# A change to a kernel

A Trainium2 kernel in raw Bass for eight cores. Each change is traced through the code before it is run; then its result is given, and at the end why.

## The inputs

From the reference program:

~~~python
kernel_name = 'mk_recurrent_d1_jaxref_2048_e7dc9e'
def setup_inputs(seed: int = 0):
    np.random.seed(seed)
    _w = jnp.asarray
    def _L0_attn_setup():
        import jax, jax.numpy as jnp
        import numpy as np
        import math
        DIM = 2048
        NUM_HEADS = 32
        HEAD_DIM = DIM // NUM_HEADS
        SEQ_LEN = 2048
        BATCH = 2
        ROPE_BASE = 10000.0
        def apply_rope(inputs, positions):
            head_dim = inputs.shape[-1]
            fraction = 2.0 * jnp.arange(head_dim // 2, dtype=inputs.dtype) / head_dim
            timescale = ROPE_BASE ** fraction
            sinusoid = positions[:, None] / timescale[None, None, :]
            sinusoid = sinusoid[..., None]
            sin = jnp.sin(sinusoid)
            cos = jnp.cos(sinusoid)
            first, second = jnp.split(inputs, 2, axis=-1)
            return jnp.concatenate([first * cos - second * sin, second * cos + first * sin], axis=-1)
        key = jax.random.key(seed)
        ks = jax.random.split(key, 9)
        s = 0.02
        inp = {'x': jax.random.normal(ks[0], (BATCH, SEQ_LEN, DIM), dtype=jnp.float32), 'wq_w': jax.random.normal(ks[1], (DIM, DIM), dtype=jnp.float32) * s, 'wq_b': jnp.zeros((DIM,), dtype=jnp.float32), 'wk_w': jax.random.normal(ks[2], (DIM, DIM), dtype=jnp.float32) * s, 'wk_b': jnp.zeros((DIM,), dtype=jnp.float32), 'wv_w': jax.random.normal(ks[3], (DIM, DIM), dtype=jnp.float32) * s, 'wv_b': jnp.zeros((DIM,), dtype=jnp.float32), 'wo_w': jax.random.normal(ks[4], (DIM, DIM), dtype=jnp.float32) * s, 'wo_b': jnp.zeros((DIM,), dtype=jnp.float32)}
        return inp
    _L0_attn_in = _L0_attn_setup()
    def _L0_ffn_setup():
        import jax, jax.numpy as jnp
        import numpy as np
        EPS = 1e-08
        def _quantize(w):
            gamma = jnp.mean(jnp.abs(w))
            return jnp.clip(jnp.round(w / (gamma + EPS)), -1.0, 1.0)
        def _bitlinear(x, w):
            return jnp.matmul(x, _quantize(w).T)
        key = jax.random.key(seed)
        k1, k2, k3, k4 = jax.random.split(key, 4)
        d, h = (2048, 5632)
        x = jax.random.normal(k1, (4, 2048, d), dtype=jnp.float32)
        w1 = jax.random.normal(k2, (h, d), dtype=jnp.float32)
        w2 = jax.random.normal(k3, (h, d), dtype=jnp.float32)
        w3 = jax.random.normal(k4, (d, h), dtype=jnp.float32)
        return {'x': x, 'w1': w1, 'w2': w2, 'w3': w3}
    _L0_ffn_in = _L0_ffn_setup()
    _d = {
        "L0_attn_x": _L0_attn_in["x"],
        "L0_attn_wq_w": _L0_attn_in["wq_w"],
        "L0_attn_wq_b": _L0_attn_in["wq_b"],
        "L0_attn_wk_w": _L0_attn_in["wk_w"],
        "L0_attn_wk_b": _L0_attn_in["wk_b"],
        "L0_attn_wv_w": _L0_attn_in["wv_w"],
        "L0_attn_wv_b": _L0_attn_in["wv_b"],
        "L0_attn_wo_w": _L0_attn_in["wo_w"],
        "L0_attn_wo_b": _L0_attn_in["wo_b"],
        "L0_ffn_w1": _L0_ffn_in["w1"],
        "L0_ffn_w2": _L0_ffn_in["w2"],
        "L0_ffn_w3": _L0_ffn_in["w3"],
    }
    _x0 = _d["L0_attn_x"]
    _d["L0_attn_x"] = jax.random.normal(jax.random.fold_in(jax.random.key(seed), 1), (8, 2048, 2048), dtype=_x0.dtype)
    del _x0
    return _d
~~~

## The kernel

This version passes the check below. Parts that the changes do not touch are left out, as marked.

~~~python
import contextlib
import numpy as np
import ml_dtypes
import concourse.bass as bass
import concourse.mybir as mybir
from concourse.bass_utils import run_bass_kernel_spmd
F32 = mybir.dt.float32
BF16 = mybir.dt.bfloat16
FP8 = mybir.dt.float8e4
AF = mybir.ActivationFunctionType
ALU = mybir.AluOpType
AX = mybir.AxisListType
L, D, H, NH = 2048, 2048, 5632, 32
LT, DT, HT, NP = L // 128, D // 128, H // 128, NH // 2
SPP = 20
NS = NP * SPP
NG = 2 * HT * 2
STEP = [(qb, kt0, kt0 == 0, kt0 + 2 == 4 * qb + 4) for qb in range(4) for kt0 in range(0, 4 * qb + 4, 2)]
BLOCK_END = {}
for _p in range(NP):
    for _i, _s in enumerate(STEP):
        if _s[3]:
# ... lines 23 to 65 stand in the diff
for _r, (_kind, _p, _a) in enumerate(RING):
    if _kind in "qk" and len(_kind) == 1:
        PIECE[_kind, _p, _a] = len(PIECE)
ROTS = {s: [] for s in range(NS + 4)}
for _s in range(NS):
    for _r in ENDS[_s]:
        if RING[_r][0] in ("q", "k"):
            ROTS[_s + 2].append(RING[_r])
GAM = {}
for _s in range(NS):
    if (_s // SPP) % 4 and _s % SPP not in (9, 13, 16, 17) and len(GAM) < NG:
        GAM[_s] = len(GAM)
assert len(GAM) == NG
# ... lines 79 to 98 left out
def build_nc():
    nc = bass.Bass("TRN2", target_bir_lowering=False, detect_race_conditions=False)
    def ext(name, sh, dt=F32):
        return nc.dram_tensor(name, sh, dt, kind="ExternalInput")
    def internal(name, sh, dt):
        return nc.dram_tensor(name, sh, dt, kind="Internal")
# ... lines 105 to 107 left out
    wo_in = ext("wo", [NP * 128, D])
    w1_in, w2_in = ext("w1", [HT * 128, DT * 128]), ext("w2", [HT * 128, DT * 128])
    w3_in = ext("w3", [HT * 128, D])
    bqk_in = ext("bqk", [128, 2 * NP])
    bv_in, bo_in = ext("bv", [1, D]), ext("bo", [1, D])
    rope_in = ext("rope", [NP * 128, 2 * L], BF16)
    cb_in = ext("cb", [128, 320], BF16)
    cf_in = ext("cf", [128, 256])
    out_t = nc.dram_tensor("out", [L, D], F32, kind="ExternalOutput")
    ctx_d = internal("ctx_d", [NP * 128, L], BF16)
    sum_d = internal("sum_d", [2, 2048], F32)
    rec_d = internal("rec_d", [2, 1024], F32)
    s_d = internal("s_d", [L, D], BF16)
    hid_d = internal("hid_d", [8 * 128, HT * 256], BF16)
    es = contextlib.ExitStack()
    def sem(name):
        return es.enter_context(nc.semaphore(name))
    def sems(name, n):
        return [sem(f"{name}{i}") for i in range(n)]
    def sb(name, sh, dt):
        return es.enter_context(nc.sbuf_tensor(name, sh, dt))
# ... lines 129 to 135 stand in the diff
    th = sb("th", [128, 3], F32)
    nth = sb("nth", [128, 3], F32)
    nmx = sb("nmx", [128, 2], F32)
    mx = sb("mx", [1, 4], F32)
    pr = sb("pr", [1, 2], F32)
    rt = sb("rt", [1, 2], F32)
# ... lines 142 to 148 stand in the diff
    TOP = nc.sbuf_top
    BASE = TOP - 204800
    def at(name, sh, dt, off):
        return nc.alloc_sbuf_tensor_at(name, sh, dt, offset=BASE + off)
    nc.sbuf_top = BASE
    XNT = at("XNT", [128, DT * L], BF16, 0)
    VB = [at(f"VB{i}", [128, LT * 512], BF16, 65536 + i * 16384) for i in range(2)]
    WV = at("WV", [128, DT * 512], BF16, 98304)
    WQK = [at(f"WQK{i}", [128, 2 * DT * 128], BF16, 114688 + i * 8192) for i in range(2)]
    RAW = at("RAW", [128, 2 * L], BF16, 131072)
    SWP = at("SWP", [128, L], BF16, 139264)
    ROT0 = at("ROT0", [128, 2 * L], BF16, 143360)
    CTXO = [at(f"CTXO{i}", [128, 512], BF16, 151552 + i * 1024) for i in range(2)]
# ... lines 162 to 169 stand in the diff
    SQ = [at(f"SQ{i}", [128, L], BF16, 196608 + i * 4096) for i in range(2)]
    XB = [at(f"XB{i}", [128, D], F32, o) for i, o in enumerate((81920, 90112, 155648, 163840, 180224))]
    XNB = [at(f"XNB{i}", [128, D], BF16, 172032 + i * 4096) for i in range(2)]
    LNJ = at("LNJ", [128, D], BF16, 151552)
    WO_PLACE = ([98304 + i * 4096 for i in range(4)] + [65536 + i * 4096 for i in range(4)]
                + [114688 + i * 4096 for i in range(4)] + [131072, 135168, 143360, 147456])
    WO = [at(f"WO{i}", [128, D], BF16, o) for i, o in enumerate(WO_PLACE)]
    BO = at("BO", [128, D], BF16, 139264)
    CTXL = [at(f"CTXL{i}", [128, NP * 256], BF16, o) for i, o in enumerate((188416, 81920, 90112))]
    SOUT = [at(f"SOUT{i}", [128, 1024], BF16, 196608 + i * 2048) for i in range(4)]
    W3R = at("W3R", [128, HT * D], FP8, 65536)
    WST = [at(f"WST{i}", [128, 2048], F32, 155648 + i * 8192) for i in range(3)]
    T8 = [at(f"T8_{i}", [128, 2 * DT * 128], FP8, 180224 + i * 4096) for i in range(2)]
    HIDS = [at(f"HIDS{i}", [128, 512], BF16, 188416 + i * 1024) for i in range(8)]
    SIG = [at(f"SIG{i}", [128, 512], BF16, 196608 + i * 1024) for i in range(4)]
    GJ = at("GJ", [128, 2048], BF16, 200704)
    HL = [at(f"HL{i}", [128, HT * 256], BF16, o) for i, o in enumerate((155648, 0, 22528))]
    XT = [at(f"XT{i}", [128, 1024], F32, 45056 + i * 4096) for i in range(4)]
    ST = [at(f"ST{i}", [128, 1024], BF16, 61440 + i * 2048) for i in range(2)]
    OT = [at(f"OT{i}", [128, 1024], F32, 180224 + i * 4096) for i in range(2)]
    GT = [at(f"GT{i}", [128, 1024], BF16, 196608 + i * 2048) for i in range(2)]
# ... lines 191 to 193 left out
    pT = banks([(f"pT{i}", [128, 1024], BF16) for i in range(4)])
    psA, psB, R0, R1, CX, SM = banks([("psA", [128, 1024], F32), ("psB", [128, 1024], F32),
                                      ("R0", [128, 512], F32), ("R1", [128, 512], F32),
                                      ("CX", [128, 512], F32), ("SM", [128, 512], F32)])
# ... lines 198 to 206 stand in the diff
    s_ctx, s_s, s_hid, s_out = sems("s_ctx", 4), sems("s_s", 4), sems("s_hid", 8), sems("s_out", 2)
    p_tr, p_ring, p_s, p_pv, p_o, p_th = (sem("p_tr"), sem("p_ring"), sem("p_s"), sem("p_pv"), sem("p_o"),
                                          sem("p_th"))
    p_x1, p_up, p_dn = sem("p_x1"), sem("p_up"), sem("p_dn")
    a_st, a_sum, a_std, a_exp, a_sig, a_g3, a_g = (sem("a_st"), sem("a_sum"), sem("a_std"), sem("a_exp"),
                                                   sem("a_sig"), sem("a_g3"), sem("a_g"))
    v_init, v_nm, v_rs, v_xn, v_xnt = sem("v_init"), sem("v_nm"), sem("v_rs"), sem("v_xn"), sem("v_xnt")
    v_ring, v_sq, v_rm, v_rot, v_pr = sem("v_ring"), sem("v_sq"), sem("v_rm"), sem("v_rot"), sem("v_pr")
    v_mask, v_zero, v_cev, v_sev, v_ra, v_rcp, v_scl = (sem("v_mask"), sem("v_zero"), sem("v_cev"),
                                                        sem("v_sev"), sem("v_ra"), sem("v_rcp"), sem("v_scl"))
    v_gam, v_gs, v_th, v_oev, v_qg, v_q = (sem("v_gam"), sem("v_gs"), sem("v_th"), sem("v_oev"), sem("v_qg"),
                                           sem("v_q"))
    v_up, v_gm, v_out = sem("v_up"), sem("v_gm"), sem("v_out")
    o_rt = sem("o_rt")
# ... lines 221 to 223 left out
    def sync_program(e):
        def load_x(t):
            e.dma_start(out=XB[t % 5][:, :], in_=x_in.ap()[t * 128:(t + 1) * 128, :]).then_inc(l_x[t % 5], 16)
        def swaps(kind, p, lb):
            n = PIECE[kind, p, lb]
            e.wait_ge(v_ring, USE[kind, p, lb] + 1)
            if n >= 4:
                e.wait_ge(v_rot, n - 3)
            c = (n % 4) * 512
            for q in range(4):
                src = (q ^ 1) * 32
                e.dma_start(out=SWP[q * 32:q * 32 + 32, c:c + 512],
                            in_=RAW[src:src + 32, rot_cols(kind, lb)]).then_inc(l_swp[n % 4], 16)
        def load_tab(p):
# ... lines 238 to 270 stand in the diff
                    e.wait_ge(v_scl, b)
                for h in range(2):
# ... lines 273 to 279 stand in the diff
                e.dma_start(out=ctx_d.ap()[p * 128:(p + 1) * 128, qb * 512:(qb + 1) * 512],
                            in_=CTXO[b % 2][:, :]).then_inc(s_ctx[qb], 16)
        def load_ctx(c):
            e.wait_ge(s_ctx[c // 2], 16 * NP)
            if c == 0:
                e.wait_ge(v_rot, 8 * NP)
            elif c < 3:
                e.wait_ge(p_pv, NS)
            else:
                e.wait_ge(p_o, 4 * (c - 2))
            e.dma_start(out=bass.AP(CTXL[c % 3], 0, [[NP * 256, 128], [256, NP], [1, 256]]),
                        in_=bass.AP(ctx_d, c * 256, [[L, 128], [128 * L, NP], [1, 256]])).then_inc(l_ctx[c % 3], 16)
        def load_stage(k):
# ... lines 293 to 298 left out
            src = {"w1": w1_in, "w2": w2_in, "g3": w3_in, "w3": w3_in}[what]
            e.dma_start(out=WST[k % 3][:, :], in_=src.ap()[j * 128:(j + 1) * 128, :]).then_inc(l_st[k % 3], 16)
        for t in range(5):
            load_x(t)
        for lt in range(LT):
            if lt + 5 < LT:
                e.wait_ge(v_xn, lt + 1)
                load_x(lt + 5)
            if lt in (6, 10, 14):
                swaps("q", 0, (lt - 6) // 4)
                swaps("k", 0, (lt - 6) // 4)
        swaps("q", 0, 3)
        swaps("k", 0, 3)
# ... lines 312 to 323 stand in the diff
            if s % SPP == SPP - 1 and s // SPP + 2 < NP:
                load_tab(s // SPP + 2)
            if s == NS - 1:
                load_ctx(0)
        for k in range(32):
            if k >= 1:
                block_steps(NS + k)
# ... lines 331 to 333 left out
            if k == 3:
                e.wait_ge(p_s, 2 * NS)
                load_stage(0)
                load_stage(1)
            if k == 9:
                e.wait_ge(v_scl, 4 * NP)
# ... lines 340 to 363 left out
        for n in range(33):
# ... lines 365 to 369 left out
            lt, c0, w = (n // 2, (n % 2) * 1024, 1024) if n < 31 else (15, 1024 + (n - 31) * 512, 512)
            e.wait_ge(v_out, n + 1)
            e.dma_start(out=out_t.ap()[lt * 128:(lt + 1) * 128, c0:c0 + w], in_=OT[n % 2][:, 0:w]
                        ).then_inc(s_out[n % 2], 16)
        e.wait_ge(s_out[0], 16 * 17)
# ... lines 375 to 384 stand in the diff
                e.wait_ge(a_sum, t)
            if t >= 2:
                e.wait_ge(a_st, t - 1)
            e.activation(LNJ[:, :], XB[t % 5][:, :], AF.Copy, accum_out=st[:, 6 * t:6 * t + 1]).then_inc(a_sum, 1)
        e.wait_ge(v_init, 2)
        total(0)
        for t in range(LT):
            if t + 1 < LT:
# ... lines 393 to 395 left out
            e.wait_ge(a_sum, min(t + 2, LT))
# ... lines 397 to 399 left out
            e.activation(st[:, c + 3:c + 4], st[:, c + 2:c + 3], AF.Sqrt, bias=eps[:, :], scale=1.0 / D
                         ).then_inc(a_std, 1)
        for s in range(NS):
            p = s // SPP
            qb, kt0, first, last = STEP[s % SPP]
            if s % SPP == 0:
                e.wait_ge(v_ring, USE["b2", p, 0] + 1)
            if s >= 2:
                e.wait_ge(p_pv, s - 1)
            for h in range(2):
                e.wait_ge(p_s, 2 * s + 1 + h)
                src, dst = PSC[h][:, :], PB[s % 2][:, h * 1024:(h + 1) * 1024]
                if last:
                    src = bass.AP(PSC[h], 256, [[1024, 128], [512, 2], [1, 256]])
                    dst = bass.AP(PB[s % 2], h * 1024 + 256, [[2048, 128], [512, 2], [1, 256]])
                g = 2 * (p % 2) + h
                e.activation(dst, src, AF.Exp, bias=negm[:, g:g + 1], scale=0.125).then_inc(a_exp, 1)
        for n in range(32):
            lt, nh = n // 2, n % 2
# ... lines 419 to 423 left out
        for ht in range(HT):
            g3 = [k for k in TILES_OF[ht] if STAGE[k][0] == "g3"]
            for lb in range(4):
# ... lines 427 to 432 left out
                for k in g3[lb - 1:lb] if lb else []:
# ... lines 434 to 437 left out
                    e.activation(GJ[:, :], WST[k % 3][:, :], AF.Abs, accum_out=gacc[:, NG + j:NG + j + 1]
# ... lines 439 to 443 left out
            if n >= 2:
                e.wait_ge(v_gm, n - 1)
            e.activation(GT[n % 2][:, 0:w], PP[min(n, 31) % 4][:, c0:c0 + w], AF.Silu).then_inc(a_g, 1)
# ... lines 447 to 456 stand in the diff
                    e.wait_ge(l_wv, 32 * (p + 1))
            if kind in ("q", "k"):
                w = (kind == "k") * DT * 128
                for dt in range(a, b):
                    t = e.matmul(bank[:, :], WQK[p % 2][:, w + dt * 128:w + dt * 128 + 128],
                                 XNT[:, dt * L + n * 512:dt * L + n * 512 + 512],
                                 start=(dt == 0), stop=(dt == DT - 1))
                if b == DT:
                    t.then_inc(p_ring, 1)
            elif kind == "V":
                for dt in range(a, b):
                    t = e.matmul(bank[:, :], XNT[:, dt * L + n * 128:dt * L + n * 128 + 128],
                                 WV[:, dt * 512:(dt + 1) * 512], start=(dt == 0), stop=(dt == DT - 1))
                if b == DT:
                    t.then_inc(p_ring, 1)
            elif kind in ("nq", "nk"):
                m = kind[1]
                e.wait_ge(v_sq, PIECE[m, p, 3] + 1)
                for lb in range(4):
                    t = e.matmul(bank[lb * 32:lb * 32 + 32, :], blk,
# ... lines 477 to 482 stand in the diff
                                 start=True, stop=True)
                t.then_inc(p_ring, 1)
            else:
                e.wait_ge(o_rt, p + 1)
                e.matmul(bank[:, 0:2], ones_f[0:1, :], rt[:, :], start=True, stop=True).then_inc(p_ring, 1)
        def scores(s):
            p = s // SPP
            qb, kt0, first, last = STEP[s % SPP]
            rt_ = ROT[p % 2]
            if s % SPP == 0:
                e.wait_ge(v_rot, 8 * (p + 1))
            for j in range(2):
                d = max(0, kt0 + j - 4 * qb) * 128
                c0 = 0 if qb == 0 and kt0 == 0 else d
                for h in range(2):
# ... lines 498 to 503 left out
                    if j == 1:
                        t.then_inc(p_s, 1)
        def context(s):
# ... lines 507 to 512 left out
            if first:
                if qb == 0:
                    e.wait_ge(v_zero, p + 1)
                    e.wait_ge(v_ring, USE["V", p // 4, 15] + 1)
                if s >= 1:
                    e.wait_ge(v_cev, 4 * p + qb)
                    e.wait_ge(v_sev, 4 * p + qb)
            v = VB[(p // 4) % 2]
            for j in range(2):
                c0 = max(0, kt0 + j - 4 * qb) * 128
                for h in range(2):
                    for q in range(2):
                        o = h * 64 + q * 32
                        vo = (kt0 + j) * 512 + (p % 4) * 128 + o
                        e.matmul(CX[o:o + 32, c0:512], v[:, vo:vo + 32],
                                 PB[s % 2][:, h * 1024 + j * 512 + c0:h * 1024 + (j + 1) * 512],
                                 start=(first and j == 0), stop=(last and j == 1))
            for h in range(2):
                for j in range(2):
                    c0 = 0 if qb == 0 and first else max(0, kt0 + j - 4 * qb) * 128
                    o = h * 64 + j * 32
                    t = e.matmul(SM[o:o + 32, c0:512], ones32,
# ... lines 535 to 541 stand in the diff
                if lt >= 2:
                    e.wait_ge(v_xnt, 2 * (lt - 2) + hf + 1)
                for j in range(8):
                    dt = hf * 8 + j
                    t = e.transpose(pT[2 * (lt % 2) + hf][:, j * 128:(j + 1) * 128],
# ... lines 547 to 556 stand in the diff
                ring_use(r, a, b)
            if s >= 1:
                context(s - 1)
            if s + 1 < NS:
                scores(s + 1)
        def out_item(n):
            lt, nh = n // 2, n % 2
            if n == 0:
                e.wait_ge(v_ring, NR)
                e.wait_ge(l_wo, 16 * 16)
            elif n < 3:
                e.wait_ge(a_exp, 2 * NS)
            else:
                e.wait_ge(v_oev, n - 2)
            c = lt // 2
            e.wait_ge(l_ctx[c % 3], 16 * (c // 3 + 1))
            for p in range(NP):
                for q in range(2):
                    o = nh * 1024 + q * 512
                    t = e.matmul(POS[n % 3][:, q * 512:(q + 1) * 512],
                                 CTXL[c % 3][:, p * 256 + (lt % 2) * 128:p * 256 + (lt % 2) * 128 + 128],
# ... lines 578 to 581 left out
        for n in range(1, 32):
            out_item(n)
            if n == 3:
                e.wait_ge(v_gs, 2)
                e.wait_ge(v_sev, 4 * NP)
                e.matmul(SM[:, 0:2], ones_f, gs[:, 0:2], start=True, stop=True).then_inc(p_th, 1)
        for it in range(4 * HT):
# ... lines 589 to 609 left out
        for n in range(32):
            lt, nh = n // 2, n % 2
# ... lines 612 to 634 left out
    def dve_program(e):
        e.memset(eps[:, :], 1e-5).then_inc(v_init, 1)
        e.memset(half[:, :], 0.5).then_inc(v_init, 1)
        def mean(t):
            c = 6 * t
            e.wait_ge(a_sum, t + 1)
            e.tensor_scalar(st[:, c + 1:c + 2], st[:, c:c + 1], -1.0 / D, None, ALU.mult).then_inc(v_nm, 1)
        def normalise(t):
# ... lines 643 to 646 left out
            e.tensor_tensor(st[:, c + 5:c + 6], st[:, c + 1:c + 2], st[:, c + 4:c + 5], ALU.mult).then_inc(v_rs, 1)
            e.wait_ge(v_rs, 2 * t + 2)
            if t >= 2:
                e.wait_ge(p_tr, 2 * (t - 1))
            e.tensor_scalar(XNB[t % 2][:, :], XB[t % 5][:, :], st[:, c + 4:c + 5], st[:, c + 5:c + 6],
                            ALU.mult, ALU.add).then_inc(v_xn, 1)
        def turned(t):
            for hf in range(2):
                e.wait_ge(p_tr, 2 * t + hf + 1)
                dst = bass.AP(XNT, hf * 8 * L + t * 128, [[DT * L, 128], [L, 8], [1, 128]])
                src = bass.AP(pT[2 * (t % 2) + hf], 0, [[1024, 128], [128, 8], [1, 128]])
# ... lines 658 to 668 stand in the diff
                                ).then_inc(v_ring, 1)
                e.wait_ge(v_ring, r + 1)
                e.tensor_tensor(SQ[kind == "k"][:, n * 512:(n + 1) * 512], RAW[:, rot_cols(kind, n)],
# ... lines 672 to 683 stand in the diff
                e.tensor_reduce(nmx[:, i:i + 1], bank[:, :], AX.X, ALU.max).then_inc(v_ring, 1)
            elif kind == "b1":
                e.tensor_reduce(mx[:, :], bass.AP(bank, 0, [[512, 1], [128, 2], [16, 2], [32, 4]]),
                                AX.X, ALU.max).then_inc(v_ring, 1)
                e.wait_ge(v_ring, r + 1)
                e.tensor_tensor(pr[:, :], mx[:, 0:2], mx[:, 2:4], ALU.mult).then_inc(v_pr, 1)
            else:
                if p >= 2:
                    e.wait_ge(a_exp, 2 * SPP * (p - 1))
                g = 2 * (p % 2)
                e.tensor_scalar(negm[:, g:g + 2], bank[:, 0:2], -0.125, None, ALU.mult).then_inc(v_ring, 1)
        def rotate(kind, p, lb):
            n = PIECE[kind, p, lb]
            c = (n % 4) * 512
# ... lines 698 to 704 stand in the diff
            e.tensor_tensor(SWP[:, c:c + 512], SWP[:, c:c + 512], TAB[:, L + lb * 512:L + (lb + 1) * 512],
                            ALU.mult).then_inc(v_rm, 1)
            e.wait_ge(v_rm, 2 * n + 2)
# ... lines 708 to 738 stand in the diff
            qb, kt0, first, last = STEP[s % SPP]
            d0 = (kt0 - 4 * qb) * 128
            e.wait_ge(a_exp, 2 * s + 2)
# ... lines 742 to 747 stand in the diff
        def quantise(k):
            what, j = STAGE[k]
            n = NQ_TO[k]
            mi = {"w1": 0, "w2": 1, "w3": 2}[what]
            if what == "w3":
                dst = W3R[:, j * D:(j + 1) * D]
# ... lines 754 to 761 left out
            e.scalar_tensor_tensor(dst, WST[k % 3][:, :], nth[:, mi:mi + 1], dst, ALU.is_le, ALU.subtract,
                                   saturate=False).then_inc(v_q, 1)
        def threshold(src, mi, w):
# ... lines 765 to 771 stand in the diff
                mean(t + 1)
# ... lines 773 to 793 stand in the diff
            for r in ENDS[s]:
                ring_out(r)
            if s in MASKS_TO:
                mask(s)
            for piece in ROTS[s]:
                rotate(*piece)
            if s in GAM:
                c = GAM[s]
                e.wait_ge(l_g[c % 2], 16 * (c // 2 + 1))
                e.tensor_reduce(gacc[:, c:c + 1], GST[c % 2][:, :], AX.X, ALU.add, apply_absolute_value=True
                                ).then_inc(v_gam, 1)
        e.wait_ge(l_bo, 16)
        for n in range(32):
            nh = n % 2
            block_steps(NS + n)
# ... lines 809 to 811 left out
            e.tensor_tensor(SOUT[n % 4][:, :], POS[n % 3][:, :], BO[:, nh * 1024:(nh + 1) * 1024], ALU.add
                            ).then_inc(v_oev, 1)
            if n == 2:
                e.wait_ge(v_gam, NG)
# ... lines 816 to 824 left out
        for ht in range(HT):
# ... lines 826 to 844 left out
            if ht == 21:
                e.wait_ge(a_g3, HT)
                e.tensor_reduce(gs[:, 2:3], gacc[:, NG:NG + HT], AX.X, ALU.add).then_inc(v_gs, 1)
        for n in range(33):
# ... lines 849 to 855 left out
            e.tensor_tensor(OT[n % 2][:, 0:w], GT[n % 2][:, 0:w], ST[m % 2][:, c0:c0 + w], ALU.mult
# ... lines 857 to 859 left out
            e.tensor_tensor(OT[n % 2][:, 0:w], OT[n % 2][:, 0:w], XT[m % 4][:, c0:c0 + w], ALU.add
                            ).then_inc(v_out, 1)
    def pool_program(e):
        def load_wqk(p):
            for m in range(2):
                w = m * DT * 128
# ... lines 866 to 871 stand in the diff
        def load_wo(p):
            e.dma_start(out=WO[p][:, :], in_=wo_in.ap()[p * 128:(p + 1) * 128, :]).then_inc(l_wo, 16)
        def root(p):
            e.wait_ge(v_pr, p + 1)
            if p == 0:
                e.wait_ge(v_init, 2)
# ... lines 878 to 913 stand in the diff
            e.dma_start(out=bass.AP(hid_d, 2 * lb * 128 * HT * 256 + ht * 256,
                                    [[HT * 256, 128], [128 * HT * 256, 2], [1, 256]]),
                        in_=bass.AP(HIDS[it % 8], 0, [[512, 128], [256, 2], [1, 256]])).then_inc(s_hid[it % 8], 16)
        e.wait_ge(p_up, 4 * HT + 1)
        for n in range(32):
            lt, c0 = n // 2, (n % 2) * 1024
            if n >= 4:
                e.wait_ge(v_out, n - 3)
            e.dma_start(out=XT[n % 4][:, :], in_=x_in.ap()[lt * 128:(lt + 1) * 128, c0:c0 + 1024]
# ... lines 923 to 925 left out
            e.dma_start(out=ST[n % 2][:, :], in_=s_d.ap()[lt * 128:(lt + 1) * 128, c0:c0 + 1024]
# ... lines 927 to 934 left out
def make_consts():
# ... lines 936 to 947 left out
    cb = np.zeros((128, 320), np.float32)
# ... lines 949 to 953 left out
    cf = np.concatenate([np.eye(128), np.ones((128, 128))], 1).astype(np.float32)
    return rope.reshape(NP * 128, 2 * L).astype(ml_dtypes.bfloat16), cb.astype(ml_dtypes.bfloat16), cf
def make_in_maps(x_all, wq, bq, wk, bk, wv, bv, wo, bo, w1, w2, w3, n_cores):
# ... lines 957 to 960 left out
    rope, cb, cf = make_consts()
# ... lines 962 to 985 left out
~~~

## The check

Each version is built for the chip and then run in the instruction-level simulator with its race detector on. The run must end, and the outputs must be finite and agree with the reference within bounds. A version can fail by a data race, a semaphore race, a deadlock, NaN or inf, wrong values, a read of memory that it has not written, or a refusal by the build. The simulator fills memory that was never written with NaN and refuses most reads of bytes that still belong to an earlier tile. The race detector takes semaphore waits and drains, with what follows from them, as order. Queue order serves between TensorE's matmuls and transposes, except in the row-tile case below; on another engine it does not order a compute instruction's write after an earlier compute instruction's read, whatever the distance. It also counts as data races, when nothing orders them, two engines on one PSUM bank and 32-partition quadrant, reads included; two matmuls from different row tiles of one tiling mode into one bank and quadrant; and two Pool instructions in which different Q7 cores both read or both write the same 16 partitions, the cores being counted from each operand's start partition. A wait on an engine's compute instruction covers its earlier compute instructions. Most reads of SBUF or PSUM bytes last written under another tensor's name are refused, padding included.

## Change 1, to the kernel above

~~~diff
--- before.py
+++ after.py
@@ -23,43 +23,68 @@
             BLOCK_END[_p * SPP + _i] = 4 * _p + _s[0]
 DIAG = [i for i in range(NS) if STEP[i % SPP][1] >= 4 * STEP[i % SPP][0]]
 MASKS_TO = {s: n + 1 for n, s in enumerate(DIAG)}
-RING = []
+RING, BANK, BEFORE = [], [], []
+_last, _next = [-1, -1], 0
+def _use(kind, p, a, bank):
+    RING.append((kind, p, a))
+    BANK.append(bank)
+    BEFORE.append(-1)
+    return len(RING) - 1
+def _follow(r):
+    BEFORE[r] = _last[BANK[r]]
+    _last[BANK[r]] = r
+def _item(kind, p, a, norm=None):
+    global _next
+    b, _next = _next, 1 - _next
+    if norm is None:
+        r = _use(kind, p, a, b)
+        _follow(r)
+        return [(r, 0, DT)]
+    rn = _use(norm[0], norm[1], 0, 1 - b)
+    r = _use(kind, p, a, b)
+    _follow(r)
+    _follow(rn)
+    return [(r, 0, DT // 2), (rn, 0, 1), (r, DT // 2, DT)]
 PRE = {}
-def _use(kind, p, a):
-    RING.append((kind, p, a))
-    return len(RING) - 1
 for _lt in range(LT):
     PRE[_lt] = []
     if _lt >= 1 and _lt % 4 == 0:
-        PRE[_lt] += [_use("q", 0, _lt // 4 - 1), _use("k", 0, _lt // 4 - 1)]
+        PRE[_lt] += _item("q", 0, _lt // 4 - 1) + _item("k", 0, _lt // 4 - 1)
     if 1 <= _lt <= 10:
-        PRE[_lt].append(_use("V", 0, _lt - 1))
-PRE[LT - 1] += [_use("q", 0, 3), _use("k", 0, 3), _use("V", 0, 10), _use("nq", 0, 0), _use("V", 0, 11),
-                _use("nk", 0, 0), _use("V", 0, 12), _use("b1", 0, 0), _use("V", 0, 13), _use("b2", 0, 0),
-                _use("V", 0, 14), _use("V", 0, 15)]
+        PRE[_lt] += _item("V", 0, _lt - 1)
+PRE[LT - 1] += (_item("q", 0, 3) + _item("k", 0, 3) + _item("V", 0, 10, ("nq", 0)) + _item("V", 0, 11, ("nk", 0))
+                + _item("V", 0, 12, ("b1", 0)) + _item("V", 0, 13, ("b2", 0)) + _item("V", 0, 14)
+                + _item("V", 0, 15))
 FILL = {s: [] for s in range(NS)}
 ENDS = {s: [] for s in range(NS)}
 for _p in range(NP - 1):
     _v = _p < 12
-    seq = [("q", 0), ("q", 1), ("q", 2), ("q", 3), ("k", 0), ("nq", 0), ("k", 1), ("k", 2), ("k", 3)]
+    _n, _g, _k = _p + 1, _p // 4 + 1, (_p % 4) * 4
+    seq = [_item("q", _n, 0), _item("q", _n, 1), _item("q", _n, 2), _item("q", _n, 3), _item("k", _n, 0),
+           _item("k", _n, 1, ("nq", _n)), _item("k", _n, 2), _item("k", _n, 3)]
     if _v:
-        seq += [("V", 0), ("nk", 0), ("V", 1), ("b1", 0), ("V", 2), ("b2", 0), ("V", 3)]
-    else:
-        seq += [("nk", 0), ("b1", 0), ("b2", 0)]
+        seq += [_item("V", _g, _k, ("nk", _n)), _item("V", _g, _k + 1, ("b1", _n)),
+                _item("V", _g, _k + 2, ("b2", _n)), _item("V", _g, _k + 3)]
     _x = 0
-    for _kind, _a in seq:
-        if _kind == "V":
-            _r = _use("V", _p // 4 + 1, (_p % 4) * 4 + _a)
+    for _r, _a, _b in [piece for item in seq for piece in item]:
+        if RING[_r][0] in ("q", "k", "V"):
+            _at = [(_x + u) * SPP // 192 if _v else (_x + u) * 17 // 128 for u in range(_b - _a)]
+            _x += _b - _a
         else:
-            _r = _use(_kind, _p + 1, _a)
-        if _kind in "qkV":
-            _at = [(_x + u) * SPP // 192 if _v else (_x + u) * 17 // 128 for u in range(DT)]
-            _x += DT
-        else:
-            _at = [_x * SPP // 192] if _v else [{"nq": _at[-1], "nk": 17, "b1": 18, "b2": 19}[_kind]]
+            _at = [_x * SPP // 192 if _v else _x * 17 // 128]
         for _i in sorted(set(_at)):
-            FILL[_p * SPP + _i].append((_r, _at.index(_i), _at.index(_i) + _at.count(_i)))
-        ENDS[_p * SPP + _at[-1]].append(_r)
+            FILL[_p * SPP + _i].append((_r, _a + _at.index(_i), _a + _at.index(_i) + _at.count(_i)))
+        if _b in (1, DT):
+            ENDS[_p * SPP + _at[-1]].append(_r)
+    if not _v:
+        for _i, _kind in ((17, "nk"), (18, "b1"), (19, "b2")):
+            _r = _use(_kind, _n, 0, _next)
+            _next = 1 - _next
+            _follow(_r)
+            FILL[_p * SPP + _i].append((_r, 0, 1))
+            ENDS[_p * SPP + _i].append(_r)
+def ends_of(pieces):
+    return [r for r, a, b in pieces if b in (1, DT)]
 NR = len(RING)
 USE = {u: r for r, u in enumerate(RING)}
 PIECE = {}
@@ -129,7 +154,8 @@
     cb = sb("cb_s", [128, 320], BF16)
     cf = sb("cf_s", [128, 256], F32)
     bqk = sb("bqk_s", [128, 2 * NP], F32)
-    bv = sb("bv_s", [128, D], BF16)
+    bv = [sb(f"bv_s{i}", [128, 512], BF16) for i in range(2)]
+    sums1 = sb("SUMS1", [128, 512], F32)
     st = sb("st", [128, 6 * LT], F32)
     gacc = sb("gacc", [128, NG + HT], F32)
     gs = sb("gs", [128, 3], F32)
@@ -142,7 +168,7 @@
     half = sb("half", [1, 2], F32)
     eps = sb("eps", [128, 1], F32)
     negm = sb("negm", [128, 4], F32)
-    rsm = sb("rsm", [128, 16], F32)
+    rsm = sb("rsm", [128, 32], F32)
     rec = sb("rec", [128, 16], F32)
     ident, tri_o, blk, ones32 = cb[:, 0:128], 128, cb[:, 256:288], cb[:, 288:320]
     ident_f, ones_f = cf[:, 0:128], cf[:, 128:256]
@@ -162,8 +188,8 @@
     ROT1 = at("ROT1", [128, 2 * L], BF16, 155648)
     ROT = [ROT0, ROT1]
     PB = [at(f"PB{i}", [128, 2048], BF16, 163840 + i * 4096) for i in range(2)]
-    CTXS = [at(f"CTXS{i}", [128, 512], F32, 172032 + i * 2048) for i in range(2)]
-    SUMS = at("SUMS", [128, 512], F32, 176128)
+    CTXS = [at(f"CTXS{i}", [128, 512], F32, o) for i, o in enumerate((172032, 174080, 153600))]
+    SUMS = [at("SUMS0", [128, 512], F32, 176128), sums1]
     RB = at("RB", [128, 512], F32, 178176)
     GST = [at(f"GST{i}", [128, 1024], F32, 180224 + i * 4096) for i in range(2)]
     TAB = at("TAB", [128, 2 * L], BF16, 188416)
@@ -198,9 +224,10 @@
     PSC, R = [psA, psB], [R0, R1]
     PP = banks([(f"PP{i}", [128, 1024], F32) for i in range(4)])
     POS = [PP[2], PP[0], PP[1]]
-    l_c, l_bv, l_bo, l_x = sem("l_c"), sem("l_bv"), sem("l_bo"), sems("l_x", 5)
+    l_cb, l_cf, l_bq, l_bv, l_bo, l_x = sem("l_cb"), sem("l_cf"), sem("l_bq"), sem("l_bv"), sem("l_bo"), sems("l_x", 5)
     l_wqk, l_wv, l_wo = sems("l_wqk", 2), sem("l_wv"), sem("l_wo")
-    l_tab, l_swp, l_g = sem("l_tab"), sems("l_swp", 4), sems("l_g", 2)
+    l_tab0, l_tab, l_swp, l_g = (sem("l_tab0"), sem("l_tab"), sems("l_swp", 4),
+                                        sems("l_g", 2))
     l_ctx, l_st, l_hl, l_hlf = sems("l_ctx", 3), sems("l_st", 3), sems("l_hl", 3), sem("l_hlf")
     l_xt, l_s = sems("l_xt", 4), sems("l_s", 2)
     h_1, h_2, h_3, h_4 = sem("h_1"), sem("h_2"), sem("h_3"), sem("h_4")
@@ -238,33 +265,25 @@
             if p >= 1:
                 e.wait_ge(v_rot, 8 * p)
             e.dma_start(out=TAB[:, :], in_=rope_in.ap()[p * 128:(p + 1) * 128, :]).then_inc(l_tab, 16)
-        def load_g(c):
-            if c >= 2:
-                e.wait_ge(v_gam, c - 1)
-            src = (w1_in, w2_in)[c // (2 * HT)]
-            r = (c % (2 * HT)) // 2
-            e.dma_start(out=GST[c % 2][:, :],
-                        in_=src.ap()[r * 128:(r + 1) * 128, (c % 2) * 1024:(c % 2) * 1024 + 1024]
-                        ).then_inc(l_g[c % 2], 16)
         def block_steps(s):
             b = BLOCK_END.get(s - 3)
             if b is not None:
                 e.wait_ge(v_sev, b + 1)
                 e.dma_start(out=sum_d.ap()[b % 2:b % 2 + 1, :].rearrange("a (g c) -> (a g) c", g=4),
-                            in_=bass.AP(SUMS, 0, [[32 * 512, 4], [1, 512]])).then_inc(h_1, 16)
+                            in_=bass.AP(SUMS[b % 2], 0, [[32 * 512, 4], [1, 512]])).then_inc(h_1, 16)
             b = BLOCK_END.get(s - 4)
             if b is not None:
                 e.wait_ge(h_1, 16 * (b + 1))
-                if b >= 1:
-                    e.wait_ge(v_ra, b)
-                e.dma_start(out=bass.AP(rsm, 0, [[16, 128], [4, 4], [1, 4]]),
+                if b >= 2:
+                    e.wait_ge(v_ra, b - 1)
+                e.dma_start(out=bass.AP(rsm, (b % 2) * 16, [[32, 128], [4, 4], [1, 4]]),
                             in_=bass.AP(sum_d, (b % 2) * 2048, [[4, 128], [512, 4], [1, 4]])).then_inc(h_2, 16)
-            b = BLOCK_END.get(s - 6)
+            b = BLOCK_END.get(s - 7)
             if b is not None:
                 e.wait_ge(v_rcp, b + 1)
                 e.dma_start(out=bass.AP(rec_d, (b % 2) * 1024, [[4, 128], [512, 2], [1, 4]]),
                             in_=bass.AP(rec, (b % 2) * 8, [[16, 128], [4, 2], [1, 4]])).then_inc(h_3, 16)
-            b = BLOCK_END.get(s - 7)
+            b = BLOCK_END.get(s - 8)
             if b is not None:
                 e.wait_ge(h_3, 16 * (b + 1))
                 if b >= 1:
@@ -273,7 +292,7 @@
                     e.dma_start(out=RB[h * 64:h * 64 + 64, :],
                                 in_=bass.AP(rec_d, (b % 2) * 1024 + h * 512, [[0, 64], [1, 512]])
                                 ).then_inc(h_4, 16)
-            b = BLOCK_END.get(s - 9)
+            b = BLOCK_END.get(s - 11)
             if b is not None:
                 e.wait_ge(v_scl, b + 1)
                 p, qb = b // 4, b % 4
@@ -312,12 +331,6 @@
         load_tab(1)
         for s in range(NS + 1):
             block_steps(s)
-            if s - 1 in GAM and GAM[s - 1] + 2 < NG:
-                load_g(GAM[s - 1] + 2)
-            if s == SPP - 4:
-                e.wait_ge(p_tr, 2 * LT)
-                load_g(0)
-                load_g(1)
             for r in ENDS.get(s, []):
                 if RING[r][0] in ("q", "k"):
                     swaps(*RING[r])
@@ -375,10 +388,9 @@
         e.wait_ge(s_out[1], 16 * 16)
         e.nop()
     def act_program(e):
-        e.dma_start(out=cb[:, :], in_=cb_in.ap()).then_inc(l_c, 16)
-        e.dma_start(out=cf[:, :], in_=cf_in.ap()).then_inc(l_c, 16)
-        e.dma_start(out=bqk[:, :], in_=bqk_in.ap()).then_inc(l_c, 16)
-        e.dma_start(out=TAB[:, :], in_=rope_in.ap()[0:128, :]).then_inc(l_tab, 16)
+        e.dma_start(out=cb[:, :], in_=cb_in.ap()).then_inc(l_cb, 16)
+        e.dma_start(out=bqk[:, :], in_=bqk_in.ap()).then_inc(l_bq, 16)
+        e.dma_start(out=cf[:, :], in_=cf_in.ap()).then_inc(l_cf, 16)
         def total(t):
             e.wait_ge(l_x[t % 5], 16 * (t // 5 + 1))
             if t >= 1:
@@ -447,10 +459,10 @@
     def pe_program(e):
         def ring_use(r, a, b):
             kind, p, n = RING[r]
-            bank = R[r % 2]
+            bank = R[BANK[r]]
             if a == 0:
-                if r >= 2:
-                    e.wait_ge(v_ring, r - 1)
+                if BEFORE[r] >= 0:
+                    e.wait_ge(v_ring, BEFORE[r] + 1)
                 if kind == "q" and n == 0:
                     e.wait_ge(l_wqk[p % 2], 32 * (p // 2 + 1))
                 if kind == "V" and n == 0:
@@ -477,6 +489,7 @@
                                  SQ[m == "k"][:, lb * 512:(lb + 1) * 512], start=True, stop=True)
                 t.then_inc(p_ring, 1)
             elif kind == "b1":
+                e.wait_ge(l_cf, 16)
                 e.wait_ge(v_ring, USE["nk", p, 0] + 1)
                 for i in range(2):
                     t = e.matmul(bank[0:1, i * 128:(i + 1) * 128], nmx[:, i:i + 1], ident_f,
@@ -535,7 +548,7 @@
                                  PB[s % 2][:, h * 1024 + j * 512 + c0:h * 1024 + (j + 1) * 512],
                                  start=first, stop=last)
             t.then_inc(p_pv, 1)
-        e.wait_ge(l_c, 48)
+        e.wait_ge(l_cb, 16)
         for lt in range(LT):
             e.wait_ge(v_xn, lt + 1)
             for hf in range(2):
@@ -547,10 +560,10 @@
                                     XNB[lt % 2][:, dt * 128:(dt + 1) * 128], ident)
                 t.then_inc(p_tr, 1)
             e.wait_ge(v_xnt, 2 * lt)
-            for r in PRE[lt]:
-                if lt == LT - 1 and r == PRE[lt][0]:
-                    e.wait_ge(v_xnt, 2 * LT)
-                ring_use(r, 0, DT if RING[r][0] in "qkV" else 1)
+            if lt == LT - 1:
+                e.wait_ge(v_xnt, 2 * LT)
+            for r, a, b in PRE[lt]:
+                ring_use(r, a, b)
         scores(0)
         for s in range(NS):
             for r, a, b in FILL[s]:
@@ -658,11 +671,12 @@
                 e.tensor_copy(dst, src).then_inc(v_xnt, 1)
         def ring_out(r):
             kind, p, n = RING[r]
-            bank = R[r % 2]
+            bank = R[BANK[r]]
             e.wait_ge(p_ring, r + 1)
             if kind in ("q", "k"):
                 b = (kind == "k") * NP + p
-                no = PIECE[kind, p, n]
+                if p == 0:
+                    e.wait_ge(l_bq, 16)
                 if p >= 1:
                     e.wait_ge(v_rot, PIECE[kind, p - 1, n] + 1)
                 e.tensor_scalar(RAW[:, rot_cols(kind, n)], bank[:, :], bqk[:, b:b + 1], None, ALU.add
@@ -672,12 +686,12 @@
                                 RAW[:, rot_cols(kind, n)], ALU.mult).then_inc(v_sq, 1)
             elif kind == "V":
                 if n == 0:
-                    e.wait_ge(l_bv, 16)
+                    e.wait_ge(l_bv, 16 * (p + 1))
                     if p == 1:
                         e.wait_ge(v_xn, LT)
                     if p >= 2:
                         e.wait_ge(p_pv, 4 * SPP * (p - 1))
-                e.tensor_tensor(VB[p % 2][:, n * 512:(n + 1) * 512], bank[:, :], bv[:, p * 512:(p + 1) * 512],
+                e.tensor_tensor(VB[p % 2][:, n * 512:(n + 1) * 512], bank[:, :], bv[p % 2][:, :],
                                 ALU.add).then_inc(v_ring, 1)
             elif kind in ("nq", "nk"):
                 i = int(kind == "nk")
@@ -698,7 +712,10 @@
             cols = rot_cols(kind, lb)
             if lb == 0 and p >= 2:
                 e.wait_ge(p_s, 2 * SPP * (p - 1))
-            e.wait_ge(l_tab, 16 * (p + 1))
+            if p == 0:
+                e.wait_ge(l_tab0, 16)
+            else:
+                e.wait_ge(l_tab, 16 * p)
             e.wait_ge(l_swp[n % 4], 64 * (n // 4 + 1))
             e.tensor_tensor(ROT[p % 2][:, cols], RAW[:, cols], TAB[:, lb * 512:(lb + 1) * 512], ALU.mult
                             ).then_inc(v_rm, 1)
@@ -708,31 +725,31 @@
             e.tensor_tensor(ROT[p % 2][:, cols], ROT[p % 2][:, cols], SWP[:, c:c + 512], ALU.add
                             ).then_inc(v_rot, 1)
         def block_steps(s):
-            b = BLOCK_END.get(s - 8)
+            b = BLOCK_END.get(s - 10)
             if b is not None:
                 e.wait_ge(h_4, 32 * (b + 1))
                 if b >= 2:
                     q = b - 2
                     e.wait_ge(s_ctx[q % 4], 16 * (q // 4 + 1))
-                e.tensor_tensor(CTXO[b % 2][:, :], CTXS[b % 2][:, :], RB[:, :], ALU.mult).then_inc(v_scl, 1)
+                e.tensor_tensor(CTXO[b % 2][:, :], CTXS[b % 3][:, :], RB[:, :], ALU.mult).then_inc(v_scl, 1)
             b = BLOCK_END.get(s - 2)
             if b is not None:
                 e.wait_ge(p_pv, s - 1)
+                if b >= 3:
+                    e.wait_ge(v_scl, b - 2)
+                e.tensor_copy(CTXS[b % 3][:, :], CX[:, :]).then_inc(v_cev, 1)
                 if b >= 2:
-                    e.wait_ge(v_scl, b - 1)
-                e.tensor_copy(CTXS[b % 2][:, :], CX[:, :]).then_inc(v_cev, 1)
-                if b >= 1:
-                    e.wait_ge(h_1, 16 * b)
-                e.tensor_copy(SUMS[:, :], SM[:, :]).then_inc(v_sev, 1)
-            b = BLOCK_END.get(s - 5)
+                    e.wait_ge(h_1, 16 * (b - 1))
+                e.tensor_copy(SUMS[b % 2][:, :], SM[:, :]).then_inc(v_sev, 1)
+            b = BLOCK_END.get(s - 6)
             if b is not None:
                 e.wait_ge(h_2, 16 * (b + 1))
                 if b >= 2:
                     e.wait_ge(h_3, 16 * (b - 1))
                 o = (b % 2) * 8
                 e.tensor_tensor(bass.AP(rec, o, [[16, 128], [4, 2], [1, 4]]),
-                                bass.AP(rsm, 0, [[16, 128], [8, 2], [1, 4]]),
-                                bass.AP(rsm, 4, [[16, 128], [8, 2], [1, 4]]), ALU.add).then_inc(v_ra, 1)
+                                bass.AP(rsm, 2 * o, [[32, 128], [8, 2], [1, 4]]),
+                                bass.AP(rsm, 2 * o + 4, [[32, 128], [8, 2], [1, 4]]), ALU.add).then_inc(v_ra, 1)
                 e.wait_ge(v_ra, b + 1)
                 e.reciprocal(rec[:, o:o + 8], rec[:, o:o + 8]).then_inc(v_rcp, 1)
         def mask(s):
@@ -742,6 +759,8 @@
             if qb == 0 and first:
                 z = bass.AP(PB[s % 2], 512, [[2048, 128], [1024, 2], [1, 128]])
                 e.memset(z, 0.0).then_inc(v_zero, 1)
+            if s == 0:
+                e.wait_ge(l_cb, 16)
             m = bass.AP(PB[s % 2], d0, [[2048, 128], [1024, 2], [640, 2], [1, 128]])
             tri = bass.AP(cb, tri_o, [[320, 128], [0, 2], [0, 2], [1, 128]])
             e.tensor_tensor(m, m, tri, ALU.mult).then_inc(v_mask, 1)
@@ -765,7 +784,6 @@
             e.tensor_scalar(th[:, mi:mi + w], src, 0.5 / (H * D), 0.5e-8, ALU.mult, ALU.add).then_inc(v_th, 1)
             e.wait_ge(v_th, 1 + 2 * (mi // 2))
             e.tensor_scalar(nth[:, mi:mi + w], th[:, mi:mi + w], -1.0, None, ALU.mult).then_inc(v_th, 1)
-        e.wait_ge(l_c, 48)
         mean(0)
         for t in range(LT):
             if t + 1 < LT:
@@ -773,21 +791,19 @@
             normalise(t)
             if t >= 1:
                 turned(t - 1)
-                for r in PRE[t - 1]:
+                for r in ends_of(PRE[t - 1]):
                     ring_out(r)
             if t in (7, 11, 15):
                 rotate("q", 0, (t - 7) // 4)
                 rotate("k", 0, (t - 7) // 4)
         turned(LT - 1)
-        late = PRE[LT - 1]
-        for r in late[:3]:
+        late = ends_of(PRE[LT - 1])
+        for r in late[:4]:
             ring_out(r)
-        ring_out(late[3])
         rotate("q", 0, 3)
-        for r in late[4:6]:
-            ring_out(r)
+        ring_out(late[4])
         rotate("k", 0, 3)
-        for r in late[6:]:
+        for r in late[5:]:
             ring_out(r)
         for s in range(NS):
             block_steps(s)
@@ -866,6 +882,7 @@
                 e.dma_start(out=WQK[p % 2][:, w:w + DT * 128],
                             in_=wqk_in.ap()[p * 128:(p + 1) * 128, w:w + DT * 128]).then_inc(l_wqk[p % 2], 16)
         def load_wv(g):
+            e.dma_start(out=bv[g % 2][:, :], in_=bass.AP(bv_in, g * 512, [[0, 128], [1, 512]])).then_inc(l_bv, 16)
             for hf in range(2):
                 e.dma_start(out=WV[:, hf * 4096:(hf + 1) * 4096],
                             in_=wv_in.ap()[g * 128:(g + 1) * 128, hf * 4096:(hf + 1) * 4096]).then_inc(l_wv, 16)
@@ -878,36 +895,54 @@
             else:
                 e.wait_ge(p_ring, USE["b2", p - 1, 0] + 1)
             e.tensor_tensor(rt[:, :], pr[:, :], half[:, :], ALU.pow).then_inc(o_rt, 1)
+        def load_g(c):
+            if c >= 2:
+                e.wait_ge(v_gam, c - 1)
+            src = (w1_in, w2_in)[c // (2 * HT)]
+            r = (c % (2 * HT)) // 2
+            e.dma_start(out=GST[c % 2][:, :],
+                        in_=src.ap()[r * 128:(r + 1) * 128, (c % 2) * 1024:(c % 2) * 1024 + 1024]
+                        ).then_inc(l_g[c % 2], 16)
         load_wv(0)
         load_wqk(0)
-        e.dma_start(out=bv[:, :], in_=bass.AP(bv_in, 0, [[0, 128], [1, D]])).then_inc(l_bv, 16)
+        e.dma_start(out=TAB[:, :], in_=rope_in.ap()[0:128, :]).then_inc(l_tab0, 16)
+        e.wait_ge(v_xn, 8)
         load_wqk(1)
         root(0)
-        for p in range(NP):
-            if p + 2 < NP:
-                e.wait_ge(p_ring, USE["k", p, 3] + 1)
-                load_wqk(p + 2)
-            if p % 4 == 0 and p // 4 + 1 < 4:
-                e.wait_ge(p_ring, USE["V", p // 4, 15] + 1)
-                load_wv(p // 4 + 1)
-            if p == 12:
-                e.wait_ge(p_ring, USE["V", 3, 15] + 1)
-                for i in range(4):
-                    load_wo(i)
-                e.wait_ge(p_pv, 12 * SPP)
-                for i in range(4, 8):
-                    load_wo(i)
-            if p == 15:
-                e.wait_ge(p_ring, NR)
-                for i in range(8, 12):
-                    load_wo(i)
-                e.wait_ge(v_rot, 8 * NP)
-                e.wait_ge(p_s, 2 * 15 * SPP)
-                for i in range(12, 16):
-                    load_wo(i)
-                e.dma_start(out=BO[:, :], in_=bass.AP(bo_in, 0, [[0, 128], [1, D]])).then_inc(l_bo, 16)
-            if p + 1 < NP:
-                root(p + 1)
+        for s in range(NS):
+            p = s // SPP
+            if s % SPP == 0:
+                if p + 2 < NP:
+                    e.wait_ge(p_ring, USE["k", p, 3] + 1)
+                    load_wqk(p + 2)
+                if p % 4 == 0 and p // 4 + 1 < 4:
+                    e.wait_ge(p_ring, USE["V", p // 4, 15] + 1)
+                    load_wv(p // 4 + 1)
+                if p == 12:
+                    e.wait_ge(p_ring, USE["V", 3, 15] + 1)
+                    for i in range(4):
+                        load_wo(i)
+                    e.wait_ge(p_pv, 12 * SPP)
+                    for i in range(4, 8):
+                        load_wo(i)
+                if p == 15:
+                    e.wait_ge(p_ring, NR)
+                    for i in range(8, 12):
+                        load_wo(i)
+                    e.wait_ge(v_rot, 8 * NP)
+                    e.wait_ge(p_s, 2 * 15 * SPP)
+                    for i in range(12, 16):
+                        load_wo(i)
+                    e.dma_start(out=BO[:, :], in_=bass.AP(bo_in, 0, [[0, 128], [1, D]])).then_inc(l_bo, 16)
+            if s == SPP - 4:
+                e.wait_ge(p_tr, 2 * LT)
+                load_g(0)
+                load_g(1)
+            for r in ENDS[s]:
+                if RING[r][0] == "b1":
+                    root(RING[r][1])
+            if s in GAM and GAM[s] + 2 < NG:
+                load_g(GAM[s] + 2)
         for it in range(4 * HT):
             ht, lb = it // 4, it % 4
             e.wait_ge(v_up, unit(it) + 1)
~~~

### Trace

1. The diff in order.
- Ring schedule: `RING`, new `BANK`, `BEFORE`; norm uses sit in the middle of a host item, on the other of R0/R1.
- `bv` becomes two [128, 512] halves; `sums1` is added; `rsm` goes to 32 columns; `CTXS` has three slots (third at 153600); `SUMS` has two.
- `l_c` splits into `l_cb`, `l_cf`, `l_bq`; `l_tab0` is added.
- SP: `load_g` leaves; the block pipeline offsets become 3, 4, 7, 8, 11, and the `rsm` wait becomes `v_ra >= b - 1`.
- ACT: three constant loads, no TAB load.
- PE: `BANK`/`BEFORE` waits, an `l_cf` wait, split items.
- DVE: offsets 10, 2, 6; moved waits; late ring order.
- Pool: per-group `bv`, TAB(0), `load_g`, roots by step.

2. Does the small space still fit? `bv` held 4096 bytes; two halves (2048) plus `sums1` (2048) make 4096, and `rsm` grows by 64. The listed small tensors add to 7448 bytes: 640+1024+128+4096+384+880+12+12+12+8+16+8+8+8+4+16+128+64. Rounding each to 32 gives 7680. The usable space of about 208 KiB less the 204800 bytes of fixed area leaves about 8,000. CTXS2 spans 153600 to 155648, between CTXO1's end and ROT1's start. It overlies only LNJ, an ACT scratch that the layer norm has finished with before DVE gets past its `a_std` waits. It fits.

3. Can the nested norm use break the ring count? For `_item("k", n, 1, ("nq", n))` with b = 0, `rn` takes the lower index and bank 1, and `r` takes bank 0. PE runs r[0:8], rn, r[8:16], so `p_ring` rises for rn and then for r, in index order. DVE drains in index order too. `BEFORE[rn]` is the preceding item on bank 1, and the next item, on bank 1, has `BEFORE = rn`. With 192 units the last slot is 191*20//192 = 19; without V it is 127*17//128 = 16, followed by 17, 18, 19. The open accumulation is alone in its bank. Closed.

4. Constants and `bv`: who orders their first reads? PE waits `l_cb` before any transpose. `bqk` is read after `l_bq`, `ident_f` after `l_cf`, and `ones_f` comes later on PE. `tri` is first read in mask(0), which waits `l_cb`. For TAB, p = 0 waits `l_tab0`, and p >= 1 waits `l_tab >= 16 * p`; SP's load_tab(1) waits `v_rot >= 8`. Group 2's `bv[0]` load follows `p_ring` of ("V", 1, 15), whose bank chain lies behind the DVE drains of group 0. All covered.

5. Can Pool's step loop lock up? At p = 0, nk runs at 136*20//192 = 14, b1 at 15 and b2 at 17. Pool does `root` at step 15 before that step's `load_g`, and steps 16 and 17 have no GAM entry. Without V, b1 is at 18 and its root comes before any `load_g` of that step; b2 is at 19. `load_g(c)` waits `v_gam >= c - 1`, which is DVE's work of the same step and does not need a later root. At p = 15, `p_ring >= NR` was reached at step 299. No cycle appears.

6. Block pipeline, data slots. The ends fall at 1, 5, 11, 19, 21, 25, ..., with gaps of 4, 6, 8, 2. CTXS[b%3] waits `v_scl >= b - 2`, so block b-3 has been read. SUMS[b%2] waits `h_1 >= 16 * (b - 1)`, so block b-2 has been stored. The half of `rsm` at (b%2)*16 waits `v_ra >= b - 1`, so its reader b-2 is done. The bytes themselves are safe.

7. Do the pipeline's semaphores keep one DMA each between waits? `h_1`: issued at end+3 and waited by SP at end+4; the next issue is at least two steps after the first. `h_3`: issued at +7 and waited by SP at +8. `h_4`: block b+1 is issued at +10 or later, after SP's `v_scl >= b + 1`, which implies DVE's `h_4` wait for b. `h_1` and `h_3` hold, and so does `h_4`, whose two DMAs a block are counted together by DVE's `h_4` wait.

8. `h_2` is waited only by DVE: `e.wait_ge(h_2, 16 * (b + 1))` at DVE step end+6. SP issues it at end+4. Take b = 3 (end 19) and b = 4 (end 21). SP issues h_2 for block 3 at SP step 23 and for block 4 at SP step 25. DVE's wait for 64 is at DVE step 25.

9. Which order does SP hold at step 25 before the second issue? `h_1 >= 80` concerns SUMS stores only. The new wait for b = 4 is `v_ra >= 3`, so block 2's add is done, which needed `h_2 >= 48`. The old form, `v_ra >= 4`, would have implied block 3's wait of 64. SP's h_3 for block 3, with `v_rcp >= 4`, comes only at step 26. The swaps of steps 23 and 24 wait `v_ring` of q1 and q2 of pair 1 (units 31 and 47 give steps 3 and 4), which DVE does in its own steps 23 and 24, before step 25. Step 24's h_1 waits `v_sev >= 5`, done at DVE step 23. Nothing there covers DVE's h_2 wait.

10. So two DMAs that both raise `h_2` can be in flight while DVE waits for 64. The Trainium skill's DMA page says that each DMA's increment is made of per-engine parts, that DMAs of one queue do not complete in order, and that two in flight on one semaphore can satisfy an earlier wait too soon. Block 4's parts could complete block 3's 64 before block 3's `rsm` columns have all landed.

11. Does an earlier gap also fail? For b = 0 and 1 (ends 1 and 5), h_2 issues at 5 and 9, but SP step 8 waits `v_rcp >= 1` for block 0. Gaps of 4, 6 and 8 are covered that way. Only the gap of 2 at each pair's end is exposed, once for each of the 15 pair boundaries.

12. Forecast: the ring, constants, Pool and data slots close. The weakened `v_ra` wait leaves an increment of `h_2` for block 4 unordered with DVE's wait for block 3. The missing order is fixed in the program, whatever the timing, so a semaphore race is expected first. An early read of `rsm` is only a possible consequence of it.

Verdict before the run: it fails with a semaphore race (chance of passing: 8 in 100).

### Result

The version failed with a semaphore race.

~~~text
SemaphoreRace: SP (I-320) increments semaphore 139:h_2 from 64 to 80 and is not ordered after DVE (I-25465)'s wait for it >= 64, which can be met by SP (I-303) (incremented it to 64) and also by this update: on hardware the wait may pass after either.
~~~

## Trying a fix

Steps 8 to 11 of the trace found it: SP's I-320 is block 4's `rsm` load, raising `h_2` from 64 to 80; I-303 is block 3's; DVE's I-25465 waits for 64. SP must see `h_2 >= 16 * b` before load b.

~~~diff
--- before.py
+++ after.py
@@ -277,4 +277,6 @@
                 if b >= 2:
                     e.wait_ge(v_ra, b - 1)
+                if b >= 1:
+                    e.wait_ge(h_2, 16 * b)
                 e.dma_start(out=bass.AP(rsm, (b % 2) * 16, [[32, 128], [4, 4], [1, 4]]),
                             in_=bass.AP(sum_d, (b % 2) * 2048, [[4, 128], [512, 4], [1, 4]])).then_inc(h_2, 16)
~~~

Each `h_2` load now follows the full landing of the loads before it, so its increment is ordered after those that DVE's earlier wait counted. The two-slot `rsm` stays. SP waits only on its own earlier DMA, so no cycle arises. `h_1`, `h_3` and `h_4` keep their own separating waits. What remains is a second fault hidden behind this one, perhaps in left-out tail code, where the block pipeline now ends later. Chance of passing: 86 in 100.

The patched version passed the check.

The passing run confirms that SP's wait for `h_2 >= 16 * b` closes the race, with `h_1`, `h_3` and `h_4` left as they were; it was not run on a chip. The patch cures the fault and keeps the two halves of `rsm`. It gives up the overlap of two `rsm` loads in flight. SP's older wait, `v_ra >= b`, is another place, at the price of the loosening.

## Why change 1 failed

The deciding rule comes from the Trainium skill's DMA page: with two DMAs in flight on one semaphore, the later one's partial increments can fill the earlier one's count. An increment that a wait did not count is safe if it is ordered after the wait or after the increments that the wait counted.

The passing kernel waited `v_ra >= b`, and that add follows DVE's own wait on `h_2` for block b - 1. By the page a chip could be harmed too: DVE could add block 3's `rsm` half before it has all landed (not run).

The trace in hindsight. The forecast before the change was right. Steps 8 to 10 decided it: steps 8 and 10 hold, and step 9 holds but for the pair that it names, corrected below. The result settles step 9's question: no other wait orders the increment.

Step 2 is false in "It overlies only LNJ": `W3R` starts at 65536 and holds 44 * 2048 = 90112 bytes, so it ends at 155648 and covers `CTXS[2]` as well.

Step 5 is false in "before that step's `load_g`" for p = 0: `GAM` skips every pair whose index is a multiple of 4, so step 15 there has no `load_g`. The order it describes holds in the pairs with V that have one.

Step 9 is false in "q1 and q2 of pair 1": the ring uses ending at steps 23 and 24 come from `_p` = 1 with `_n = _p + 1`, so pair 2. Its conclusion stands.

Step 7 leaves out DVE's own waits on `h_1` and `h_3`. The patched version passed with the lines of both unchanged, so its conclusion holds for them under the check.

To carry over. When a buffer is doubled and the wait before its refill is loosened by one block, check whether that wait was also what kept a single DMA at a time on the shared completion semaphore, trying the shortest gap between blocks.
